# Paced issue of the FAR row gathers on the GpSimd queue in `edge_attention`

A Trainium2 kernel in raw Bass, reviewed for correctness before it was run.

## The reference

~~~python
import numpy as np
import jax
import jax.numpy as jnp
def _softmax(x, axis=-1):
    return jax.nn.softmax(x, axis=axis)
def _gelu(x):
    return jax.nn.gelu(x, approximate=True)
def _silu(x):
    return jax.nn.silu(x)
def _sigmoid(x):
    return jax.nn.sigmoid(x)
def _layernorm(x, axis=-1, eps=1e-05):
    m = jnp.mean(x, axis=axis, keepdims=True)
    v = jnp.var(x, axis=axis, keepdims=True)
    return (x - m) / jnp.sqrt(v + eps)
def _scatter_add(tgt, idx, src, axis=0):
    return tgt.at[idx].add(src)
def _segment_sum(src, seg, n):
    return jax.ops.segment_sum(src, seg, n)
kernel_name = 'mk_gnn_resnorm_d4_gnn_r16_31638f'
def setup_inputs(seed: int=0):
    np.random.seed(seed)
    _w = jnp.asarray
    def _rec_inputs():
        import jax
        import jax.numpy as jnp
        _gk = jax.random.key(seed)
        x = -0.0003713 + 1 * jax.random.normal(jax.random.fold_in(_gk, 1), (6250, 128), jnp.float32)
        src = jax.random.randint(jax.random.fold_in(_gk, 2), (200000,), 0, 6250, jnp.int32)
        dst = jnp.minimum((6250 * jax.random.uniform(jax.random.fold_in(_gk, 3), (200000,)) ** 2.0).astype(jnp.int32), 99999)
        _o = jnp.argsort(dst, stable=True)
        src = src[_o]
        dst = dst[_o]
        return (x, src, dst)
    x, src, dst = _rec_inputs()
    def _L0_gnn_setup():
        import jax, jax.numpy as jnp
        import numpy as np
        N_NODES = 6250
        N_EDGES = 100000
        IN_FEATS = 128
        OUT_FEATS = 128
        key = jax.random.key(seed)
        k1, k2, k3, k4, k5, k6 = jax.random.split(key, 6)
        stdv = 1.0 / np.sqrt(OUT_FEATS)
        h = jax.random.normal(k1, (N_NODES, IN_FEATS), dtype=jnp.float32)
        norm = jax.random.uniform(k2, (N_NODES, 1), dtype=jnp.float32)
        weight = jax.random.uniform(k3, (IN_FEATS, OUT_FEATS), dtype=jnp.float32, minval=-stdv, maxval=stdv)
        bias = jax.random.uniform(k4, (OUT_FEATS,), dtype=jnp.float32, minval=-stdv, maxval=stdv)
        src = jax.random.randint(k5, (N_EDGES,), 0, N_NODES, dtype=jnp.int32)
        dst = jax.random.randint(k6, (N_EDGES,), 0, N_NODES, dtype=jnp.int32)
        return {'h': h, 'norm': norm, 'weight': weight, 'bias': bias, 'src': src, 'dst': dst}
    _L0_gnn_all = _L0_gnn_setup()
    _L0_gnn_in = {k: v for k, v in _L0_gnn_all.items() if k in ('weight', 'bias')}
    del _L0_gnn_all
    def _L1_gnn_setup():
        import jax, jax.numpy as jnp
        import numpy as np
        N_NODES = 6250
        N_EDGES = 100000
        IN_FEATS = 128
        OUT_FEATS = 128
        key = jax.random.key(seed)
        k1, k2, k3, k4, k5, k6 = jax.random.split(key, 6)
        feat = jax.random.normal(k1, (N_NODES, IN_FEATS), dtype=jnp.float32)
        src = jax.random.randint(k2, (N_EDGES,), 0, N_NODES, dtype=jnp.int32)
        dst = jax.random.randint(k3, (N_EDGES,), 0, N_NODES, dtype=jnp.int32)
        gain = float(np.sqrt(2.0))
        limit = gain * float(np.sqrt(6.0 / (IN_FEATS + OUT_FEATS)))
        w_neigh = jax.random.uniform(k4, (OUT_FEATS, IN_FEATS), minval=-limit, maxval=limit, dtype=jnp.float32)
        w_self = jax.random.uniform(k5, (OUT_FEATS, IN_FEATS), minval=-limit, maxval=limit, dtype=jnp.float32)
        b_self = jax.random.uniform(k6, (OUT_FEATS,), minval=-0.05, maxval=0.05, dtype=jnp.float32)
        return {'feat': feat, 'w_neigh': w_neigh, 'w_self': w_self, 'b_self': b_self, 'src': src, 'dst': dst}
    _L1_gnn_all = _L1_gnn_setup()
    _L1_gnn_in = {k: v for k, v in _L1_gnn_all.items() if k in ('w_neigh', 'w_self', 'b_self')}
    del _L1_gnn_all
    def _L2_gnn_setup():
        import jax, jax.numpy as jnp
        import numpy as np
        N_NODES = 6250
        N_EDGES = 100000
        IN_DIM = 128
        OUT_DIM = 128
        key = jax.random.key(seed)
        k_x, k_e, k_w1, k_b1, k_w2, k_b2 = jax.random.split(key, 6)
        x = jax.random.normal(k_x, (N_NODES, IN_DIM), dtype=jnp.float32)
        edge_index = jax.random.randint(k_e, (2, N_EDGES), 0, N_NODES, dtype=jnp.int64)
        s1 = 1.0 / np.sqrt(IN_DIM)
        s2 = 1.0 / np.sqrt(OUT_DIM)
        W1 = jax.random.uniform(k_w1, (IN_DIM, OUT_DIM), minval=-s1, maxval=s1, dtype=jnp.float32)
        b1 = jax.random.uniform(k_b1, (OUT_DIM,), minval=-s1, maxval=s1, dtype=jnp.float32)
        W2 = jax.random.uniform(k_w2, (OUT_DIM, OUT_DIM), minval=-s2, maxval=s2, dtype=jnp.float32)
        b2 = jax.random.uniform(k_b2, (OUT_DIM,), minval=-s2, maxval=s2, dtype=jnp.float32)
        return {'x': x, 'edge_index': edge_index, 'W1': W1, 'b1': b1, 'W2': W2, 'b2': b2}
    _L2_gnn_all = _L2_gnn_setup()
    _L2_gnn_in = {k: v for k, v in _L2_gnn_all.items() if k in ('W1', 'b1', 'W2', 'b2')}
    del _L2_gnn_all
    def _L3_gnn_setup():
        import jax, jax.numpy as jnp
        import numpy as np
        N_NODES = 3125
        N_EDGES = 50000
        D_IN = 128
        D_OUT = 128
        key = jax.random.key(seed)
        ks = jax.random.split(key, 6)
        x = jax.random.normal(ks[0], (N_NODES, D_IN), dtype=jnp.float32)
        edge_index = jax.random.randint(ks[1], (2, N_EDGES), 0, N_NODES, dtype=jnp.int32)
        s1 = 1.0 / np.sqrt(2 * D_IN)
        s2 = 1.0 / np.sqrt(D_IN)
        W1 = jax.random.normal(ks[2], (2 * D_IN, D_IN), dtype=jnp.float32) * s1
        b1 = jnp.zeros((D_IN,), dtype=jnp.float32)
        W2 = jax.random.normal(ks[3], (D_IN, 1), dtype=jnp.float32) * s2
        b2 = jnp.zeros((1,), dtype=jnp.float32)
        Wl = jax.random.normal(ks[4], (D_IN, D_OUT), dtype=jnp.float32) * s2
        bl = jnp.zeros((D_OUT,), dtype=jnp.float32)
        return {'x': x, 'edge_index': edge_index, 'W1': W1, 'b1': b1, 'W2': W2, 'b2': b2, 'Wl': Wl, 'bl': bl}
    _L3_gnn_all = _L3_gnn_setup()
    _L3_gnn_in = {k: v for k, v in _L3_gnn_all.items() if k in ('W1', 'b1', 'W2', 'b2', 'Wl', 'bl')}
    del _L3_gnn_all
    return {'x': x, 'src': src, 'dst': dst, 'L0_gnn_weight': _L0_gnn_in['weight'], 'L0_gnn_bias': _L0_gnn_in['bias'], 'L1_gnn_w_neigh': _L1_gnn_in['w_neigh'], 'L1_gnn_w_self': _L1_gnn_in['w_self'], 'L1_gnn_b_self': _L1_gnn_in['b_self'], 'L2_gnn_W1': _L2_gnn_in['W1'], 'L2_gnn_b1': _L2_gnn_in['b1'], 'L2_gnn_W2': _L2_gnn_in['W2'], 'L2_gnn_b2': _L2_gnn_in['b2'], 'L3_gnn_W1': _L3_gnn_in['W1'], 'L3_gnn_b1': _L3_gnn_in['b1'], 'L3_gnn_W2': _L3_gnn_in['W2'], 'L3_gnn_b2': _L3_gnn_in['b2'], 'L3_gnn_Wl': _L3_gnn_in['Wl'], 'L3_gnn_bl': _L3_gnn_in['bl']}
def reference(x, src, dst, L0_gnn_weight, L0_gnn_bias, L1_gnn_w_neigh, L1_gnn_w_self, L1_gnn_b_self, L2_gnn_W1, L2_gnn_b1, L2_gnn_W2, L2_gnn_b2, L3_gnn_W1, L3_gnn_b1, L3_gnn_W2, L3_gnn_b2, L3_gnn_Wl, L3_gnn_bl):
    import jax
    import jax.numpy as jnp
    def _L0_gnn_ref(h, norm, weight, bias, src, dst):
        import jax, jax.numpy as jnp
        import numpy as np
        N_NODES = 6250
        N_EDGES = 100000
        IN_FEATS = 128
        OUT_FEATS = 128
        h = h @ weight
        h = h * norm
        msg = h[src]
        agg = jax.ops.segment_sum(msg, dst, num_segments=N_NODES)
        out = agg * norm + bias
        return jax.nn.relu(out)
    def _L1_gnn_ref(feat, w_neigh, w_self, b_self, src, dst):
        import jax, jax.numpy as jnp
        import numpy as np
        N_NODES = 6250
        N_EDGES = 100000
        IN_FEATS = 128
        OUT_FEATS = 128
        h = jnp.einsum('ni,oi->no', feat, w_neigh)
        msg = h[src]
        summed = jax.ops.segment_sum(msg, dst, num_segments=N_NODES)
        deg = jax.ops.segment_sum(jnp.ones((src.shape[0],), feat.dtype), dst, num_segments=N_NODES)
        h_neigh = summed / jnp.maximum(deg, 1.0)[:, None]
        rst = jnp.einsum('ni,oi->no', feat, w_self) + b_self + h_neigh
        return rst
    def _L2_gnn_ref(x, edge_index, W1, b1, W2, b2):
        import jax, jax.numpy as jnp
        import numpy as np
        N_NODES = 6250
        N_EDGES = 100000
        IN_DIM = 128
        OUT_DIM = 128
        src, dst = (edge_index[0], edge_index[1])
        agg = jax.ops.segment_sum(x[src], dst, num_segments=N_NODES)
        h = x + agg
        h = jax.nn.relu(h @ W1 + b1)
        return h @ W2 + b2
    def _L3_gnn_ref(x, edge_index, W1, b1, W2, b2, Wl, bl):
        import jax, jax.numpy as jnp
        import numpy as np
        N_NODES = 3125
        N_EDGES = 50000
        D_IN = 128
        D_OUT = 128
        row, col = (edge_index[0], edge_index[1])
        n, d = x.shape
        xc = x[row]
        xn = x[col]
        h = jax.nn.relu(xc @ W1[:d] + xn @ W1[d:] + b1)
        mask = jax.nn.sigmoid(h @ W2 + b2)[:, 0]
        seg_sum = jax.ops.segment_sum(mask, row, num_segments=n)
        w = mask / (seg_sum[row] + 1e-09)
        agg = jax.ops.segment_sum(w[:, None] * xn, row, num_segments=n)
        deg = jax.ops.segment_sum(jnp.ones_like(mask), row, num_segments=n)
        out_emb = jnp.where((deg > 0)[:, None], 0.5 * x + 0.5 * agg, x)
        return jax.nn.relu(out_emb @ Wl + bl)
    edge_index = jnp.stack([src, dst])
    deg = jnp.maximum(jax.ops.segment_sum(jnp.ones(dst.shape, jnp.float32), dst, num_segments=6250), 1.0)
    deg_isqrt = deg ** (-0.5)
    x = _layernorm(x + _L0_gnn_ref(x, deg_isqrt[:, None], L0_gnn_weight, L0_gnn_bias, src, dst), axis=-1)
    x = _layernorm(x + _L1_gnn_ref(x, L1_gnn_w_neigh, L1_gnn_w_self, L1_gnn_b_self, src, dst), axis=-1)
    x = _layernorm(x + _L2_gnn_ref(x, edge_index, L2_gnn_W1, L2_gnn_b1, L2_gnn_W2, L2_gnn_b2), axis=-1)
    x = _layernorm(x + _L3_gnn_ref(x, edge_index, L3_gnn_W1, L3_gnn_b1, L3_gnn_W2, L3_gnn_b2, L3_gnn_Wl, L3_gnn_bl), axis=-1)
    return x
_drawn_inputs = setup_inputs
def setup_inputs(seed=0):
    import zlib
    import numpy as np
    out = dict(_drawn_inputs(seed))
    spreads = {'L3_gnn_b1': (0.0, 0.8), 'L3_gnn_bl': (0.0, 0.1)}
    factors = {'L2_gnn_b1': 4.569, 'L3_gnn_W1': 3.647, 'L3_gnn_W2': 4.023}
    for name, (base, spread) in spreads.items():
        noise = np.random.default_rng([zlib.crc32(name.encode()), seed]).standard_normal(out[name].shape)
        drawn = base * np.exp(spread * noise) if base else spread * noise
        out[name] = jnp.asarray(drawn.astype(out[name].dtype))
    for name, factor in factors.items():
        out[name] = (out[name] * factor).astype(out[name].dtype)
    return out
~~~

## The kernel before

This version passed the check below.

Parts that the change does not touch are left out, as marked.

~~~python
import concourse.bass as bass
from concourse import mybir
from contextlib import ExitStack
F32 = mybir.dt.float32
F16 = mybir.dt.float16
BF16 = mybir.dt.bfloat16
I32 = mybir.dt.int32
U16 = mybir.dt.uint16
ALU = mybir.AluOpType
ACT = mybir.ActivationFunctionType
AX = mybir.AxisListType
P = 128
N_NODES = 6250
N_EDGES = 200000
D = 128
NT = -(-N_NODES // P)
NP = NT * P
SC = 1616
CJ = 13
SCP = CJ * P
K = 16
Q = 4
LANES = 64
BLOCKS = -(-N_EDGES // (P * K))
CC = BLOCKS * K
ROWS = 2 * SC + P
DB = 512
NB = -(-NP // DB)
NQ = NB * NT
LEAST = 3
GROUPS = SC // 4
NEAR = GROUPS // 3
TURNS = 104
PLAN_ROWS = 212
ACT_FROM = 5
SPAN = 8192
REST = N_NODES - (NT - 1) * P
TG = 7
NG = NT // TG
GW = TG * P
# ... lines 41 to 55 left out
def load_columns(nc, m, src, dst):
    WHOLE = N_EDGES // SCP
    PART = N_EDGES - WHOLE * SCP
    NO_SRC, NO_DST = 127 * P, 60 * P
    with ExitStack() as ctx:
        sb = lambda n, s, d: ctx.enter_context(nc.sbuf_tensor(n, s, d))
        sem = lambda n: nc.alloc_semaphore("lc_" + n)
# ... lines 63 to 66 left out
        pss = ctx.enter_context(nc.psum_tensor("src_cols_ps", [P, 4 * 512], F32))
        psd = ctx.enter_context(nc.psum_tensor("dst_cols_ps", [P, 4 * 512], F32))
# ... lines 69 to 83 left out
        @block.gpsimd
        def _(gp):
            ch = Chain(gp, s_const)
            nc.gpsimd.memset(m.ones[:, :], 1.0).then_inc(s_const, 1)
            nc.gpsimd.iota(m.iota512[:, :], pattern=[[1, DB]], base=0, channel_multiplier=0, allow_small_or_imprecise_dtypes=True).then_inc(s_const, 1)
# ... lines 89 to 156 left out
def rank_columns(nc, m):
    PARTS = ((0, 26), (26, 50), (50, 74), (74, BLOCKS))
    SEGS = len(PARTS)
    SB = max(b1 - b0 for b0, b1 in PARTS)
    W = SB * K
    cols = lambda s: slice(PARTS[s][0] * K, PARTS[s][1] * K)
    width = lambda s: (PARTS[s][1] - PARTS[s][0]) * K
    R = 4
    T2 = 64 + NT
    BITS = 7
    with ExitStack() as ctx:
        sb = lambda n, s, d: ctx.enter_context(nc.sbuf_tensor(n, s, d))
        sem = lambda n: nc.alloc_semaphore("rk_" + n)
# ... lines 170 to 183 left out
        ps = ctx.enter_context(nc.psum_tensor("rank_ps", [P, R, 512], F32))
        psc = ctx.enter_context(nc.psum_tensor("tile_count_ps", [P, 512], F32))
        psb = ctx.enter_context(nc.psum_tensor("row_base_ps", [P, 512], F32))
        psr = ctx.enter_context(nc.psum_tensor("row_ps", [P, 512], F32))
# ... lines 188 to 303 left out
def permute_columns(nc, m):
    OWN = 12
    SUB = 14
    SUBS = BLOCKS // SUB
    PAIRS = SUB // 2
    KQ = K // Q
    assert K - OWN == Q and SUBS % 2 == 1 and NT % PAIRS == 0
    with ExitStack() as ctx:
        sb = lambda n, s, d: ctx.enter_context(nc.sbuf_tensor(n, s, d))
        sem = lambda n: nc.alloc_semaphore("pm_" + n)
# ... lines 314 to 324 left out
        ps = ctx.enter_context(nc.psum_tensor("perm_ps", [P, 2, 512], F32))
        psd = ctx.enter_context(nc.psum_tensor("degree_ps", [P, 512], F32))
        psh = ctx.enter_context(nc.psum_tensor("degree_hot_ps", [P, 512], F32))
        s_lane, s_hot, s_step, s_seen, s_begun, s_begun_pe, s_used, s_high, s_full, s_both, s_added, s_counts, s_parts, s_deg, s_v = (
            sem(n) for n in ("lane", "hot", "step", "seen", "begun", "begun_pe", "used", "high", "full", "both", "added", "counts", "parts", "deg", "v"))
        s_put = [sem("put0"), sem("put1")]
        block = ctx.enter_context(nc.Block())
# ... lines 332 to 370 left out
        @block.gpsimd
        def _(gp):
            def send(n, h):
                nc.gpsimd.tensor_tensor(rec[:, h, :], both[:, h, 0, :], both[:, h, 1, :], ALU.add).then_inc(s_added, 1)
                gp.wait_ge(s_added, n + 1)
                gp.sem_inc(s_seen, 1)
                nc.gpsimd.indirect_dma_start(m.rec[h], bass.IndirectOffsetOnAxis(ap=rows[:, h:h + 1], axis=0), rec[:, h, :], None,
                                             compute_op=ALU.add).then_inc(s_put[h], 16)
            for h in (0, 1):
                gp.wait_ge(s_both, h + 3)
                send(h, h)
            with gp.Fori(1, BLOCKS // 2) as i:
                for h in (0, 1):
                    n = i * 2 + h
                    gp.wait_ge(s_both, n + 3)
                    gp.wait_ge(s_put[h], i * 16)
                    gp.sem_inc(s_begun, 1)
                    send(n, h)
            for h in (0, 1):
                gp.wait_ge(s_put[h], BLOCKS // 2 * 16)
        @block.scalar
        def _(act):
# ... lines 393 to 444 left out
def bucket_ranges(nc, m, a):
    NJ = SCP // P
    HALF = 7 * (NQ // 7) // 7 * 4
    with ExitStack() as ctx:
        sb = lambda n, s, d: ctx.enter_context(nc.sbuf_tensor(n, s, d))
        sem = lambda n: nc.alloc_semaphore(n)
# ... lines 451 to 468 left out
        HELD = 4
# ... lines 470 to 475 left out
        psT = ctx.enter_context(nc.psum_tensor("lanes_ps", [P, 4, 512], F32))
        psC = ctx.enter_context(nc.psum_tensor("count_ps", [P, 2, 2, 512], F32))
# ... lines 478 to 480 left out
        scan_dram = nc.dram_tensor("chunk_scans", [2, SCP], F32).ap()
# ... lines 482 to 496 left out
        GIVEN = 2
# ... lines 498 to 522 left out
        @block.gpsimd
        def _(gp):
            nc.gpsimd.iota(m.row_ids[:, :], pattern=[[P, 2]], base=0, channel_multiplier=1, allow_small_or_imprecise_dtypes=True).then_inc(s_iota, 1)
            nc.gpsimd.iota(cid[:, :], pattern=[[P, NJ]], base=0, channel_multiplier=1, allow_small_or_imprecise_dtypes=True).then_inc(s_iota, 1)
            nc.gpsimd.iota(thr[:, :].rearrange("p (b t) -> p b t", t=NT), pattern=[[DB, NB], [SPAN, NT]], base=0, channel_multiplier=0, allow_small_or_imprecise_dtypes=True).then_inc(s_iota, 1)
            for g in range(NG):
                for r in (0, 1):
                    gp.wait_ge(s_part, (1 if g == 0 and r == 0 else 2 + 3 * (g - 1) if r == 0 else 3 * g + 3 if g + 1 < NG else 3 * g + 2))
                    nc.gpsimd.tensor_tensor(scaled[:, g % 2, :, :], scaled[:, g % 2, :, :], part(r, g), ALU.subtract).then_inc(s_rest, 1)
        @block.scalar
# ... lines 533 to 665 left out
def plan_edges(nc, m):
    BLK = [(b, min(P, GROUPS - b)) for b in range(0, GROUPS, P)]
    NB4 = len(BLK)
    with ExitStack() as ctx:
        sb = lambda n, s, d=F32: ctx.enter_context(nc.sbuf_tensor("pl_" + n, s, d))
        sem = lambda n: nc.alloc_semaphore("pl_" + n)
# ... lines 672 to 683 left out
        psv = ctx.enter_context(nc.psum_tensor("pl_values_ps", [P, NB4, 16], F32))
        psf = ctx.enter_context(nc.psum_tensor("pl_far_ps", [P, 512], F32))
        psn = ctx.enter_context(nc.psum_tensor("pl_near_ps", [P, 512], F32))
# ... lines 687 to 701 left out
        @block.gpsimd
        def _(gp):
            gen = dict(allow_small_or_imprecise_dtypes=True)
            nc.gpsimd.iota(ordinal[:, :], pattern=[[1, GROUPS]], base=1, channel_multiplier=0, **gen).then_inc(s_const, 1)
# ... lines 706 to 771 left out
def shared(nc, ctx):
    m = Mem()
    sb = lambda n, s, d: ctx.enter_context(nc.sbuf_tensor(n, s, d))
# ... lines 775 to 787 left out
    m.chunk_lines = nc.dram_tensor("chunk_lines", [5 * CJ, P], F32).ap()
    m.low_rows = nc.dram_tensor("low_rows", [SCP, P], F16).ap()
    m.near_rows = nc.dram_tensor("near_rows", [SCP, P], F16).ap()
    m.plan = nc.dram_tensor("plan_rows", [PLAN_ROWS, 32], I32).ap()
    m.out_deg = sb("out_deg", [P, NQ], F32)
    m.adj = nc.dram_tensor("adjacency", [NQ // 7, P, 7 * DB], F16).ap()
    m.adj32 = nc.dram_tensor("adjacency32", [NQ // 7, P, 7 * DB], F32).ap()
    m.rec = [nc.dram_tensor(f"records{h}", [ROWS, LANES], F32).ap() for h in (0, 1)]
    return m
def for_edges(nc, m, ctx):
    sb = lambda n, s, d: ctx.enter_context(nc.sbuf_tensor(n, s, d))
# ... lines 799 to 801 left out
def sort_edges(nc, m, src, dst):
    with ExitStack() as ctx:
        sb = lambda n, s, d: ctx.enter_context(nc.sbuf_tensor(n, s, d))
# ... lines 805 to 831 left out
def build_adjacency(nc, m, adj, dt, when, name, lhs=None, parts=0):
    with ExitStack() as ctx:
        sb = lambda n, s, d: ctx.enter_context(nc.sbuf_tensor(name + n, s, d))
        sem = lambda n: nc.alloc_semaphore(name + n)
# ... lines 836 to 838 left out
        ps = ctx.enter_context(nc.psum_tensor(name + "adj_ps", [P, TG, 512], F32))
        agg_ps = ctx.enter_context(nc.psum_tensor(name + "agg_ps", [P, 512], F32))
# ... lines 841 to 849 left out
        HALVES = ((0, 4), (4, TG))
        EARLY = 4
# ... lines 852 to 855 left out
        COUNTS = (1 << 20) - 1
# ... lines 857 to 1028 left out
def aggregate(nc, m, adj, lhs, parts, dt, when, name, here=None, earlier=0):
    SLOTS = NG if dt != F32 else 3
    LAST = NP - (NB - 1) * DB
    with ExitStack() as ctx:
        sb = lambda n, s, d: ctx.enter_context(nc.sbuf_tensor(name + n, s, d))
        sem = lambda n: nc.alloc_semaphore(name + n)
        ring = sb("adj_ring", [P, SLOTS, TG * DB], dt)
        ps = ctx.enter_context(nc.psum_tensor(name + "agg_ps", [P, 2, 512], F32))
# ... lines 1037 to 1039 left out
        PAIRS = (NB - 1) // 2
# ... lines 1041 to 1092 left out
EPS = 1e-5
# ... lines 1094 to 1099 left out
class RowNorm:
    def __init__(self, nc, m, ctx, name):
        self.nc, self.m = nc, m
        sb = lambda n, s: ctx.enter_context(nc.sbuf_tensor(name + n, s, F32))
        self.stats, self.mv = sb("bn_stats", [P, TG, 6]), sb("mean_var", [P, NT, 2])
        self.var, self.std, self.rstd, self.off = sb("var_eps", [P, NT]), sb("std", [P, NT]), sb("rstd", [P, NT]), sb("off", [P, NT])
        self.s_var, self.s_std, self.s_rstd = (nc.alloc_semaphore(name + n) for n in ("var", "std", "rstd"))
# ... lines 1107 to 1128 left out
def layer0(nc, m):
    with ExitStack() as ctx:
        sem = lambda n: nc.alloc_semaphore("l0_" + n)
        norm = RowNorm(nc, m, ctx, "l0_")
        t = ctx.enter_context(nc.sbuf_tensor("l0_t", [P, TG, D], F32))
        ps = ctx.enter_context(nc.psum_tensor("l0_ps", [P, 2, 2 * 512], F32))
# ... lines 1135 to 1169 left out
        @block.gpsimd
        def _(gp):
            for g in range(NG):
                gp.wait_ge(s_hi, g + 1)
                nc.gpsimd.tensor_tensor(wide(lo, g), wide(m.xs, g), wide(hi, g), ALU.subtract)
def layer1(nc, m):
    with ExitStack() as ctx:
        sem = lambda n: nc.alloc_semaphore("l1_" + n)
        norm = RowNorm(nc, m, ctx, "l1_")
        t = ctx.enter_context(nc.sbuf_tensor("l1_t", [P, TG, D], F32))
        xt = ctx.enter_context(nc.sbuf_tensor("l1_xt", [P, 2, GW], F32))
        psx = ctx.enter_context(nc.psum_tensor("l1_psx", [P, 2 * 512], F32))
        psn = ctx.enter_context(nc.psum_tensor("l1_psn", [P, 2 * 512], F32))
        pss = ctx.enter_context(nc.psum_tensor("l1_pss", [P, 2, 2 * 512], F32))
# ... lines 1184 to 1225 left out
        @block.gpsimd
        def _(gp):
            for g in range(NG):
                nc.gpsimd.tensor_tensor(wide(m.y, g), wide(m.xs, g), rows(m.b1[:, :]), ALU.add).then_inc(s_xb, 1)
            for g in range(NG):
                gp.wait_ge(s_hi, g + 1)
                nc.gpsimd.tensor_tensor(wide(lo, g), wide(m.xs, g), wide(hi, g), ALU.subtract)
        @block.vector
# ... lines 1234 to 1249 left out
def layer2(nc, m):
    W = 4
    N = -(-NT // W)
# ... lines 1253 to 1256 left out
    with ExitStack() as ctx:
        sb = lambda n, s: ctx.enter_context(nc.sbuf_tensor("l2_" + n, s, F32))
        sem = lambda n: nc.alloc_semaphore("l2_" + n)
        norm = RowNorm(nc, m, ctx, "l2_")
        spare = m.parts[:, 2, :, :].rearrange("p t d -> p (t d)").bitcast(F32)
        ht, gt, xt = (spare[:, k * 2 * W * P:(k + 1) * 2 * W * P].rearrange("p (h w) -> p h w", h=2) for k in range(3))
        psx = ctx.enter_context(nc.psum_tensor("l2_psx", [P, 2, 512], F32))
        psg, pso, psy = (ctx.enter_context(nc.psum_tensor("l2_" + n, [P, 512], F32)) for n in ("psg", "pso", "psy"))
        psu = ctx.enter_context(nc.psum_tensor("l2_psu", [P, W, 2 * D], F32))
        s_v, s_T, s_h, s_g, s_gt, s_mm, s_y, s_xb, s_x, s_back, s_xt, s_uv, s_u, s_kept, s_put = (
            sem(n) for n in ("v", "T", "h", "g", "gt", "mm", "y", "xb", "x", "back", "xt", "uv", "u", "kept", "put"))
        block = ctx.enter_context(nc.Block())
        @block.tensor
        def _(pe):
            def turned(i):
                if i >= 2:
                    pe.wait_ge(s_h, i - 1)
                for k in range(count(i)):
                    ins = nc.tensor.transpose(psx[:, i % 2, k * P:(k + 1) * P], m.xs[:, first(i) + k, :], m.ident[:, :])
                ins.then_inc(s_T, 1)
            def hidden(i):
                pe.wait_ge(s_h, i + 1)
                if i >= 1:
                    pe.wait_ge(s_gt, i)
                w = count(i) * P
                nc.tensor.matmul(psg[:, 0:w], m.w21[:, :], ht[:, i % 2, 0:w], start=True, stop=True).then_inc(s_g, 1)
            def result(i):
                pe.wait_ge(s_gt, i + 1)
                if i >= 1:
                    pe.wait_ge(s_y, i)
                for k in range(count(i)):
                    ins = nc.tensor.matmul(pso[:, k * P:(k + 1) * P], gt[:, i % 2, k * P:(k + 1) * P], m.w22[:, :], start=True, stop=True)
                ins.then_inc(s_mm, 1)
            def turned_back(i):
                pe.wait_ge(s_x, i + 1)
                if i >= 1:
                    pe.wait_ge(s_xt, i)
                for k in range(count(i)):
                    ins = nc.tensor.transpose(psy[:, k * P:(k + 1) * P], m.x_next[:, first(i) + k, :], m.ident[:, :])
                ins.then_inc(s_back, 1)
            def for_edges(i):
                pe.wait_ge(s_xt, i + 1)
                if i >= 1:
                    pe.wait_ge(s_kept, i)
                for k in range(count(i)):
                    ins = nc.tensor.matmul(psu[:, k, :], xt[:, i % 2, k * P:(k + 1) * P], m.w31[:, :, :].rearrange("p a o -> p (a o)"), start=True, stop=True)
                ins.then_inc(s_uv, 1)
            turned(0)
            for i in range(N + 2):
                if i + 1 < N:
                    turned(i + 1)
                if i < N:
                    hidden(i)
                if i >= 2:
                    turned_back(i - 2)
                if i < N:
                    result(i)
                if i >= 2:
                    for_edges(i - 2)
        @block.vector
        def _(dve):
            ch = Chain(dve, s_v)
            def sums(i):
                dve.wait_ge(s_T, i + 1)
                if i >= 2:
                    dve.wait_ge(s_g, i - 1)
                w = count(i) * P
                nc.vector.tensor_tensor(ht[:, i % 2, 0:w], psx[:, i % 2, 0:w], m.agg_t[:, first(i) * P:last(i) * P], ALU.add).then_inc(s_h, 1)
            sums(0)
            for i in range(N + 2):
                if i + 1 < N:
                    sums(i + 1)
                if 1 <= i <= N:
                    norm.inverse(dve, ch, i - 1, first(i - 1), last(i - 1))
                if i < N:
                    dve.wait_ge(s_mm, i + 1)
                    dve.wait_ge(s_xb, i + 1)
                    nc.vector.tensor_tensor(of(m.y, i), pso[:, 0:count(i) * P].rearrange("p (t d) -> p t d", d=D), of(m.y, i), ALU.add).then_inc(s_y, 1)
                    dve.wait_ge(s_y, i + 1)
                    norm.statistics(ch, first(i), last(i))
                if i >= 2:
                    dve.wait_ge(s_uv, i - 1)
                    nc.vector.tensor_tensor(of(m.u, i - 2), psu[:, 0:count(i - 2), 0:D], rows(m.b31[:, :], count(i - 2)), ALU.add).then_inc(s_u, 1)
        @block.scalar
        def _(act):
            for i in range(N + 2):
                if 1 <= i <= N:
                    norm.root(act, i - 1, first(i - 1), last(i - 1))
                if i < N:
                    act.wait_ge(s_g, i + 1)
                    if i >= 2:
                        act.wait_ge(s_mm, i - 1)
                    w = count(i) * P
                    nc.scalar.activation(gt[:, i % 2, 0:w], psg[:, 0:w], ACT.Relu, bias=m.b21[:, 0:1]).then_inc(s_gt, 1)
                if i >= 2:
                    act.wait_ge(s_back, i - 1)
                    if i >= 4:
                        act.wait_ge(s_uv, i - 3)
                    w = count(i - 2) * P
                    nc.scalar.activation(xt[:, i % 2, 0:w], psy[:, 0:w], ACT.Copy).then_inc(s_xt, 1)
                if 1 <= i <= N:
                    norm.apply(act, i - 1, first(i - 1), last(i - 1)).then_inc(s_x, 1)
                if i >= 2:
                    act.wait_ge(s_u, i - 1)
                    nc.scalar.activation(of(m.v, i - 2), psu[:, 0:count(i - 2), D:2 * D], ACT.Copy).then_inc(s_kept, 1)
        @block.gpsimd
        def _(gp):
            for i in range(N):
                nc.gpsimd.tensor_tensor(of(m.y, i), of(m.xs, i), rows(m.b22[:, :], count(i)), ALU.add).then_inc(s_xb, 1)
        @block.sync
        def _(sp):
            for i in range(N):
                nodes = m.table[first(i) * P:last(i) * P, :].rearrange("(t p) w -> p t w", p=P)
                sp.wait_ge(s_x, i + 1)
                sp.wait_ge(s_kept, i + 1)
                sp.dma_start(nodes, of(m.vx, i).rearrange("p t c d -> p t (c d)")).then_inc(s_put, 16)
            sp.wait_ge(s_put, N * 16)
def edge_attention(nc, m):
    G = 4
    FAR, NEARBY, KINDS = (0, 1), 2, (0, 1, 2)
    AW = D + 1
    ROW = 2 * D
    with ExitStack() as ctx:
        sb = lambda n, s, d: ctx.enter_context(nc.sbuf_tensor("ea_" + n, s, d))
        sem = lambda n: nc.alloc_semaphore("ea_" + n)
        lo16 = sb("src_low", [P, SCP], F16)
        ramp = sb("ramp", [P, P, G], F16)
        steps = sb("steps", [1, 2, 32], I32)
        row_s = sb("row_stage", [P, 2, 2, G], I32)
        spare = m.x_last[:, :, :].rearrange("p t d -> p (t d)")
        GOT, NEAR = 4 * G * (ROW + 4), G * (D + 4)
        got = spare[:, 0:GOT].rearrange("p (h g k w) -> p h g k w", h=2, g=2, k=G)
        lo = sb("low_rows", [P, 2, 3, G * P], F16)
        rel = sb("near_rows", [P, 2, G * P], F16)
        hot = sb("onehot", [P, 2, 3, P, G], F16)
        hot_t = sb("onehot_t", [P, 3, G, P], F32)
        hot_d = spare[:, GOT + NEAR:GOT + NEAR + 2 * G * P].rearrange("p (a k e) -> p a k e", a=2, k=G)
        tail = lambda t: t[:, SCP:SCP + 3 * G * D].rearrange("p (g k d) -> p g k d", g=3, k=G)
        hot_m = tail(m.slot_dst)
        near_x = spare[:, GOT:GOT + NEAR].rearrange("p (k w) -> p k w", k=G)
        z = tail(m.slot_src)
        dot = sb("dot", [P, 3, G], F32)
        mask = sb("mask", [P, 3, G], F32)
        psz = ctx.enter_context(nc.psum_tensor("ea_psz", [P, 2, G, D], F32))
        psv = ctx.enter_context(nc.psum_tensor("ea_psv", [P, G, 2, D], F32))
        psa = ctx.enter_context(nc.psum_tensor("ea_psa", [P, 2, G, 256], F32))
        row_of = m.slot_dst[:, 0:SCP].bitcast(I32)
        s_v, s_ones, s_rows, s_near_x, s_add, s_seen, s_seen_sp, s_seen_dve, s_seen_pe, s_read, s_read_pe = (
            sem(n) for n in ("v", "ones", "rows", "near_x", "add", "seen", "seen_sp", "seen_dve", "seen_pe", "read", "read_pe"))
        s_hot_t, s_u, s_z, s_dot, s_mask, s_hot, s_hot_m, s_agg = (
            [sem(f"{n}{g}") for g in KINDS] for n in ("hot_t", "u", "z", "dot", "mask", "hot", "hot_m", "agg"))
        s_steps, s_low = ([sem(f"{n}{h}") for h in (0, 1)] for n in ("steps", "low"))
        s_got = [[sem(f"got{h}{g}") for g in FAR] for h in (0, 1)]
        block = ctx.enter_context(nc.Block())
        def load(eng, h, c0, n):
            return nc.values_load_multi_w_load_instructions(steps[0:1, h, c0:c0 + n], engines=(eng.engine,), min_val=0, max_val=SC + G,
                                                            skip_runtime_bounds_check_because="the plan holds tiles and columns")[1]
        def tile_at(v, top=NT - 1):
            return nc.s_assert_within(v, 0, top, skip_runtime_bounds_check_because="a tile's number")
        def trips(eng):
            return eng.value_load(m.pairs[0:1, 0:1], min_val=2, max_val=TURNS)
        def turns(eng, step, first=(0, 1), after=None):
            for t in first:
                step(t, t, 0, t)
            end = trips(eng)
            with eng.Fori(1, end) as i:
                for h in (0, 1):
                    step(i * 2 + h, h, i, 2 + h)
            if after:
                after(end)
        @block.gpsimd
        def _(gp):
            def step(t, h, i, seen):
                for g in FAR:
                    gp.wait_ge(s_rows, t * 2 + (g + 1))
                    if seen >= 2:
                        gp.wait_ge(s_agg[g], t - 1)
                    gp.sem_inc(s_seen, 1)
                    for k in range(G):
                        nc.gpsimd.indirect_dma_start(got[:, h, g, k, 0:ROW], None, m.table, bass.IndirectOffsetOnAxis(ap=row_s[:, h, g, k:k + 1], axis=0)).then_inc(s_got[h][g], 16)
            nc.gpsimd.iota(ramp[:, :, :], pattern=[[1, P], [0, G]], base=0, channel_multiplier=0, allow_small_or_imprecise_dtypes=True).then_inc(s_ones, 1)
            turns(gp, step)
        @block.sync
        def _(sp):
            def fetch_steps(row, slot):
                sp.dma_start(steps[0:1, slot, :], m.plan[bass.ds(row, 1), :]).then_inc(s_steps[slot], 16)
            def fetch_rows(slot, h):
                base = load(sp, slot, 28, 4)
                for g in KINDS:
                    c = nc.s_assert_within(base[g], 0, SC, skip_runtime_bounds_check_because="the plan holds columns")
                    sp.dma_start(lo[:, h, g, :], m.low_rows[bass.ds(c, G), :].rearrange("(o a) b -> o (a b)", o=1).broadcast_to([P, G * P])).then_inc(s_low[h], 16)
                sp.dma_start(rel[:, h, :], m.near_rows[bass.ds(c, G), :].rearrange("(o a) b -> o (a b)", o=1).broadcast_to([P, G * P])).then_inc(s_low[h], 16)
            def step(t, h, i, seen):
                sp.wait_ge(s_steps[1 - h], i * 16 + (16 + 16 * h))
                sp.sem_inc(s_seen_sp, 1)
                if seen >= 1:
                    for g in KINDS:
                        sp.wait_ge(s_hot_t[g], t)
                sp.sem_inc(s_seen_sp, 1)
                fetch_rows(1 - h, 1 - h)
                sp.wait_ge(s_read, t + 1)
                sp.sem_inc(s_seen_sp, 1)
                if seen >= 1:
                    sp.wait_ge(s_read_pe, t)
                sp.sem_inc(s_seen_sp, 1)
                fetch_steps(t + 2, h)
            fetch_steps(0, 0)
            fetch_steps(1, 1)
            sp.wait_ge(s_steps[0], 16)
            fetch_rows(0, 0)
            turns(sp, step)
        @block.vector
        def _(dve):
            ch = Chain(dve, s_v)
            nc.vector.memset(m.acc[:, :, :], 0.0)
            dve.sem_inc(s_add, 16)
            nc.vector.memset(near_x[:, :, :], 1.0)
            nc.vector.memset(got[:, :, :, :, ROW:ROW + 4], 1.0).then_inc(s_ones, 1)
            nc.vector.tensor_copy(lo16[:, :], m.slot_src[:, 0:SCP])
            ai = m.slot_dst[:, SCP:2 * SCP].bitcast(I32)
            ch(nc.vector.tensor_copy(ai, m.slot_dst[:, 0:SCP]))
            ch(nc.vector.tensor_scalar(ai, ai, SPAN - 1, None, ALU.bitwise_and))
            ch(nc.vector.tensor_scalar(row_of, ai, float(NP - 1), None, ALU.min))
            dve.wait_ge(s_ones, 2)
            def stage_rows(base, h):
                for g in FAR:
                    c = nc.s_assert_within(base[g], 0, SC, skip_runtime_bounds_check_because="the plan holds columns")
                    nc.vector.tensor_copy(row_s[:, h, g, :], row_of[:, bass.ds(c, G)]).then_inc(s_rows, 1)
            def one_hots(base, t, h, seen):
                for g in KINDS:
                    if seen >= 1:
                        dve.wait_ge(s_hot_m[g], t)
                    c = nc.s_assert_within(base[g], 0, SC, skip_runtime_bounds_check_because="the plan holds columns")
                    nc.vector.tensor_tensor(hot[:, h, g, :, :], lo16[:, bass.ds(c, G)].unsqueeze(1).broadcast_to([P, P, G]), ramp[:, :, :], ALU.is_equal).then_inc(s_hot[g], 1)
            def transposed(g, h, t=None):
                flat = lambda x: x.rearrange("p k e -> p (k e)")
                ins = nc.vector.tensor_scalar(flat(hot_t[:, g, :, :]), lo[:, h, g, :], m.row_ids[:, 0:1], None, ALU.is_equal)
                if g == NEARBY:
                    for a in (0, 1):
                        ins = nc.vector.tensor_scalar(flat(hot_d[:, a, :, :]), rel[:, h, :], m.row_ids[:, a:a + 1], None, ALU.is_equal)
                ins.then_inc(s_hot_t[g], 1)
            def add(t, g, k, tile, home, seen):
                if k == 0:
                    dve.wait_ge(s_agg[g], t)
                if seen >= 2 or g or k:
                    dve.wait_ge(s_add, t * 12 + (g * G + k + 4))
                dst = m.acc[:, bass.ds(tile_at(tile), 1), :].rearrange("p o w -> p (o w)")
                ins = nc.vector.tensor_tensor(dst, dst, psa[:, home, k, 0:AW], ALU.add)
                ins.then_inc(s_add, 1)
            def step(t, h, i, seen):
                dve.wait_ge(s_steps[1 - h], i * 16 + (16 + 16 * h))
                dve.sem_inc(s_seen_dve, 1)
                v = load(dve, 1 - h, 16, 16)
                dve.sem_inc(s_read, 1)
                base = v[12:15]
                stage_rows(base, 1 - h)
                one_hots(base, t, 1 - h, seen)
                for g in KINDS:
                    adds = [lambda k=k: add(t, g, k, v[4 * g + k], (h + 1 + g) % 2, seen) for k in range(G)] if seen >= 1 else [lambda: None] * G
                    dve.wait_ge(s_u[g], t + 1)
                    if g in FAR:
                        dve.wait_ge(s_got[h][g], i * (16 * G) + 16 * G)
                        nc.vector.tensor_tensor(z[:, g, :, :], psz[:, g, :, :], got[:, h, g, :, 0:D], ALU.add).then_inc(s_z[g], 1)
                        adds[0]()
                        dve.wait_ge(s_z[g], t + 1)
                    else:
                        adds[0]()
                        dve.wait_ge(s_near_x, t + 1)
                    if seen >= 1:
                        dve.wait_ge(s_mask[g], t)
                    for k in range(G):
                        score = z[:, g, k, :] if g in FAR else psv[:, k, 0, :]
                        ins = nc.vector.scalar_tensor_tensor(z[:, g, k, :], score, 0.0, m.w32[:, :], ALU.max, ALU.mult, accum_out=dot[:, g, k:k + 1])
                        if k == G - 1:
                            ins.then_inc(s_dot[g], 1)
                        if k in (0, 2):
                            adds[1 + k // 2]()
                    if g == 0:
                        dve.wait_ge(s_low[1 - h], i * 64 + (64 + 64 * h))
                    transposed(g, 1 - h, t)
                    adds[3]()
            def after(end):
                dve.wait_ge(s_steps[1], end * 16 + 16)
                dve.sem_inc(s_seen_dve, 1)
                v = load(dve, 1, 16, 16)
                for g in KINDS:
                    for k in range(G):
                        add(end * 2, g, k, v[4 * g + k], (1 + g) % 2, 2)
                dve.wait_ge(s_add, end * 24 + 16)
                dve.sem_inc(s_seen_dve, 1)
            dve.wait_ge(s_steps[0], 16)
            base = load(dve, 0, 28, 4)
            dve.sem_inc(s_read, 1)
            stage_rows(base, 0)
            one_hots(base, 0, 0, 0)
            dve.wait_ge(s_low[0], 64)
            for g in KINDS:
                transposed(g, 0)
            turns(dve, step, after=after)
        @block.tensor
        def _(pe):
            def lookups(t, g, tiles, first, seen):
                pe.wait_ge(s_hot_t[g], t + 1)
                if seen >= 1:
                    pe.wait_ge((s_dot if g == NEARBY else s_z)[g], t)
                of = lambda table, v: table[:, bass.ds(v, 1), :].rearrange("p o w -> p (o w)")
                if g == NEARBY:
                    if seen >= 1:
                        pe.wait_ge(s_near_x, t)
                    for k in range(G):
                        near = [tile_at(first[k], NT - 2) + a for a in (0, 1)]
                        pair = lambda a: m.vx[:, bass.ds(near[a], 1), :, :].rearrange("p o c d -> p (o c d)")
                        nc.tensor.matmul(psv[:, k, :, :].rearrange("p c d -> p (c d)"), hot_d[:, 0, k, :], pair(0), start=True, stop=False)
                        nc.tensor.matmul(psv[:, k, 0, :], hot_t[:, g, k, :], of(m.u, tile_at(tiles[k])), start=False, stop=False)
                        ins = nc.tensor.matmul(psv[:, k, :, :].rearrange("p c d -> p (c d)"), hot_d[:, 1, k, :], pair(1), start=False, stop=True)
                    ins.then_inc(s_u[g], 1)
                else:
                    for k in range(G):
                        ins = nc.tensor.matmul(psz[:, g, k, :], hot_t[:, g, k, :], of(m.u, tile_at(tiles[k])), start=True, stop=True)
                    ins.then_inc(s_u[g], 1)
            def sums(t, g, h, home, seen):
                pe.wait_ge(s_hot_m[g], t)
                if seen >= 2 or g == NEARBY:
                    pe.wait_ge(s_add, t * 12 + 4 * g)
                for k in range(G):
                    what = near_x[:, k, 0:AW] if g == NEARBY else got[:, h, g, k, D:D + AW]
                    ins = nc.tensor.matmul(psa[:, home, k, 0:AW], hot_m[:, g, k, :], what, start=True, stop=True)
                ins.then_inc(s_agg[g], 1)
            def step(t, h, i, seen):
                pe.wait_ge(s_steps[1 - h], i * 16 + (16 + 16 * h))
                pe.sem_inc(s_seen_pe, 1)
                v = load(pe, 1 - h, 0, 16)
                pe.sem_inc(s_read_pe, 1)
                for g in KINDS:
                    lookups(t, g, v[4 * g:4 * g + 4], v[12:16], seen)
                    if seen >= 1:
                        sums(t, g, 1 - h, (h + 1 + g) % 2, seen)
            def after(end):
                for g in KINDS:
                    sums(end * 2, g, 1, (1 + g) % 2, 2)
            turns(pe, step, after=after)
        @block.scalar
        def _(act):
            def step(t, h, i, seen):
                for g in KINDS:
                    if g == NEARBY:
                        act.wait_ge(s_u[g], t + 1)
                        if seen >= 1:
                            act.wait_ge(s_agg[g], t)
                        nc.scalar.activation(near_x[:, :, 0:D], psv[:, :, 1, :], ACT.Copy).then_inc(s_near_x, 1)
                    act.wait_ge(s_dot[g], t + 1)
                    nc.scalar.activation(mask[:, g, :], dot[:, g, :], ACT.Sigmoid, bias=m.b32[:, 0:1]).then_inc(s_mask[g], 1)
                    act.wait_ge(s_mask[g], t + 1)
                    act.wait_ge(s_hot[g], t + 1)
                    if seen >= 1:
                        act.wait_ge(s_agg[g], t)
                    for k in range(G):
# ... lines 1614 to 1617 left out
def finish(nc, m, out):
    with ExitStack() as ctx:
        sb = lambda n, s: ctx.enter_context(nc.sbuf_tensor("fi_" + n, s, F32))
        sem = lambda n: nc.alloc_semaphore("fi_" + n)
# ... lines 1622 to 1625 left out
        psx = ctx.enter_context(nc.psum_tensor("fi_psx", [P, 2, 2 * 512], F32))
        pso = ctx.enter_context(nc.psum_tensor("fi_pso", [P, 2, 2 * 512], F32))
# ... lines 1628 to 1709 left out
def program(nc, a, out):
    with ExitStack() as ctx:
# ... lines 1712 to 1714 left out
        sb = lambda n, s: ctx.enter_context(nc.sbuf_tensor(n, s, F32))
        m.parts = ctx.enter_context(nc.sbuf_tensor("parts", [P, 3, NT, P], U16))
# ... lines 1717 to 1725 left out
        def with_y(step, *args):
            with nc.sbuf_tensor(step.__name__ + "_y", [P, NT, D], F32) as y:
# ... lines 1728 to 1731 left out
        here = [ctx.enter_context(nc.semaphore(f"adj_here{g}")) for g in range(NG)]
# ... lines 1733 to 1747 left out
        m.table = nc.dram_tensor("edge_table", [NP, 2 * D], F32).ap()
# ... lines 1749 to 1754 left out
def kernel(x, src, dst, L0_gnn_weight, L0_gnn_bias, L1_gnn_w_neigh, L1_gnn_w_self, L1_gnn_b_self, L2_gnn_W1, L2_gnn_b1,
# ... lines 1756 to 1765 left out
    a = {n: nc.dram_tensor(n, v.shape, mybir.dt.from_np(v.dtype), kind="ExternalInput").ap() for n, v in arrays.items()}
    out = nc.dram_tensor("out", (N_NODES, D), F32, kind="ExternalOutput").ap()
# ... lines 1768 to 1771 left out
~~~

## The change

The change limits how many indirect gathers from `m.table` the GpSimd queue has outstanding. Before each gather, the queue waits on the completion count of the gather issued two places earlier. That gather may lie in the same group, in the previous `g`, in the other half `h`, or in the previous loop trip. About two gathers are then in flight, and the consumers' waits stay as they were.

~~~diff
--- before.py
+++ after.py
@@ -1432,8 +1432,17 @@
                     if seen >= 2:
                         gp.wait_ge(s_agg[g], t - 1)
                     gp.sem_inc(s_seen, 1)
                     for k in range(G):
+                        if k >= 2:
+                            gp.wait_ge(s_got[h][g], i * (16 * G) + 16 * (k - 1))
+                        elif g:
+                            gp.wait_ge(s_got[h][0], i * (16 * G) + 16 * (G - 1 + k))
+                        elif h:
+                            gp.wait_ge(s_got[0][1], i * (16 * G) + 16 * (G - 1 + k))
+                        elif seen >= 2:
+                            gp.wait_ge(s_got[1][1], i * (16 * G) + 16 * (k - 1))
+                        gp.sem_inc(s_seen, 1)
                         nc.gpsimd.indirect_dma_start(got[:, h, g, k, 0:ROW], None, m.table, bass.IndirectOffsetOnAxis(ap=row_s[:, h, g, k:k + 1], axis=0)).then_inc(s_got[h][g], 16)
             nc.gpsimd.iota(ramp[:, :, :], pattern=[[1, P], [0, G]], base=0, channel_multiplier=0, allow_small_or_imprecise_dtypes=True).then_inc(s_ones, 1)
             turns(gp, step)
         @block.sync
~~~

## The check

The check is the build for the chip, then a run in the instruction-level simulator with its race detector on. The run must end, and the outputs must be finite and agree with the reference within bounds. The ways it can end:

A. it passes
B. a data race: two accesses to the same memory (SBUF, PSUM or DRAM) that nothing orders, a PSUM bank conflict among them
C. a semaphore race: a wait that different increments can meet, or an increment or clear that is not ordered with a wait and can change what the wait sees
D. deadlock or hang: instructions wait on each other for ever, whether the build finds the cycle, the simulator stops, or the run times out
E. NaN or inf turns up in an output or on the way
F. wrong values: finite, but they differ from the reference by more than the check allows
G. a read of memory that was never written or still holds another tile's data, or an access out of bounds
H. the build refuses the kernel: no space, an operand or instruction that the hardware rules do not allow, or a check of the builder such as low-precision accumulation
I. the chip stops the program with an error

## The review, before the run

**What changed.** Only the GpSimd stream of `edge_attention` changes. Destinations, offsets and increments of the gathers are the same. New are a wait and a `gp.sem_inc(s_seen, 1)` before each gather.

**Counts.** Each group `(h, g)` issues four gathers, each adding 16 to `s_got[h][g]`. The semaphore therefore stands at `i*64` when its group starts in trip `i`, and at `i*64+64` when it ends.
- `k=2` and `k=3` wait on their own semaphore for `i*64+16` and `i*64+32`.
- `g=1`, `k=0,1` wait on `s_got[h][0]` for `i*64+48` and `i*64+64`.
- `h=1, g=0` waits on `s_got[0][1]` for `i*64+48` and `i*64+64`.
- `h=0, g=0` with `seen >= 2` waits on `s_got[1][1]` for `i*64-16` and `i*64`. With `i >= 1` these are the third and fourth gather of the previous trip.
- In the two peeled turns `i` is 0, so the values are 16, 32, 48 and 64. Turn 0 with `g=0`, `k<2` waits for nothing.

**Deadlock.** Every awaited count comes from gathers already issued earlier on the same queue. They depend on no later instruction, so no cycle appears. No threshold exceeds what has been issued.

**Buffers.** `got[:, h, g]` is still protected from reuse by `gp.wait_ge(s_agg[g], t - 1)`. `row_s` is still read after `s_rows`. DVE still waits for the full `i * (16 * G) + 16 * G`, and PE reads `got` behind that chain. Data order is no weaker than before, and values, shapes and PSUM use are untouched.

**Semaphore range and build.** `s_seen` gains eight per turn, roughly 2,000 in all, below the 6,656 that `s_got` already reaches at 104 trips. The new waits are plain affine expressions of `i`, the form already in use. Each new wait is followed by its own `sem_inc`.

**Least trusted: the partial counts.** Take `h=0, g=0, i=0`. Gathers `k=0` and `k=1` are issued with no wait between them, and both increment `s_got[0][0]`. Then `k=2` executes `gp.wait_ge(s_got[0][0], 16)`.
- Either gather can supply that 16. On the chip, so can a mixture of engine completions from both.
- The wait is meant to say that `k=0` has landed, but it does not identify which gather landed.
- The same holds at `k=3`: 32 can come from `k=0` plus `k=1`, or from one of those plus `k=2`.
- It holds again at each `k=0` wait for 48, where two gathers of the awaited group may be outstanding.
- Only the `k=1` waits for a group's full 64 are unambiguous.

The Trainium skill's "DMA: Bandwidth & Descriptors" says that DMAs on one queue do not complete in order. It also says that two in flight on one semaphore can fill each other's count, and asks for one semaphore per in-flight slot. Issue order on GpSimd therefore does not close this.

The visible surrounding code avoids the pattern.
- `s_steps`, `s_low` and `s_put` in `permute_columns` are split by half.
- `s_low` takes four DMAs but is awaited only at multiples of 64.
- The old code awaited `s_got` only at multiples of 64, when no later group on it could have been issued.

The new waits are the first here to stop part-way through a batch of DMAs sharing a semaphore. No data depends on which gather met the wait, so values should remain right. A detector that checks whether a wait has a unique set of increments would still object, at the first turn's `k=2`. The remaining way to pass is a detector that treats one SWDGE queue as completing in order, or that ignores ambiguous pacing waits.

**Chances.** A 24%, B 4%, C 65%, D 3%, E 0.5%, F 1%, G 0.5%, H 1.5%, I 0.5%.

Forecast: C

## The result

The version failed with a semaphore race.

~~~text
SemaphoreRace: Pool (I-20054) waits for semaphore $146 ea_got00 >= 16, which can be met by Pool (I-20048) (incremented it to 16) and also by Pool (I-20052) (incremented it to 32): on hardware the wait may pass after either.
~~~

## The repair

A later version passed the same check. Against the failing version:

~~~diff
--- before.py
+++ after.py
@@ -1400,19 +1400,19 @@
         psz = ctx.enter_context(nc.psum_tensor("ea_psz", [P, 2, G, D], F32))
         psv = ctx.enter_context(nc.psum_tensor("ea_psv", [P, G, 2, D], F32))
         psa = ctx.enter_context(nc.psum_tensor("ea_psa", [P, 2, G, 256], F32))
         row_of = m.slot_dst[:, 0:SCP].bitcast(I32)
         s_v, s_ones, s_rows, s_near_x, s_add, s_seen, s_seen_sp, s_seen_dve, s_seen_pe, s_read, s_read_pe = (
             sem(n) for n in ("v", "ones", "rows", "near_x", "add", "seen", "seen_sp", "seen_dve", "seen_pe", "read", "read_pe"))
         s_hot_t, s_u, s_z, s_dot, s_mask, s_hot, s_hot_m, s_agg = (
             [sem(f"{n}{g}") for g in KINDS] for n in ("hot_t", "u", "z", "dot", "mask", "hot", "hot_m", "agg"))
         s_steps, s_low = ([sem(f"{n}{h}") for h in (0, 1)] for n in ("steps", "low"))
-        s_got = [[sem(f"got{h}{g}") for g in FAR] for h in (0, 1)]
+        s_got = [[[sem(f"got{h}{g}{k}") for k in range(G)] for g in FAR] for h in (0, 1)]
         block = ctx.enter_context(nc.Block())
         def load(eng, h, c0, n):
             return nc.values_load_multi_w_load_instructions(steps[0:1, h, c0:c0 + n], engines=(eng.engine,), min_val=0, max_val=SC + G,
                                                             skip_runtime_bounds_check_because="the plan holds tiles and columns")[1]
         def tile_at(v, top=NT - 1):
             return nc.s_assert_within(v, 0, top, skip_runtime_bounds_check_because="a tile's number")
         def trips(eng):
             return eng.value_load(m.pairs[0:1, 0:1], min_val=2, max_val=TURNS)
         def turns(eng, step, first=(0, 1), after=None):
@@ -1428,27 +1428,27 @@
         def _(gp):
             def step(t, h, i, seen):
                 for g in FAR:
                     gp.wait_ge(s_rows, t * 2 + (g + 1))
                     if seen >= 2:
                         gp.wait_ge(s_agg[g], t - 1)
                     gp.sem_inc(s_seen, 1)
                     for k in range(G):
                         if k >= 2:
-                            gp.wait_ge(s_got[h][g], i * (16 * G) + 16 * (k - 1))
+                            gp.wait_ge(s_got[h][g][k - 2], i * 16 + 16)
                         elif g:
-                            gp.wait_ge(s_got[h][0], i * (16 * G) + 16 * (G - 1 + k))
+                            gp.wait_ge(s_got[h][0][G - 2 + k], i * 16 + 16)
                         elif h:
-                            gp.wait_ge(s_got[0][1], i * (16 * G) + 16 * (G - 1 + k))
+                            gp.wait_ge(s_got[0][1][G - 2 + k], i * 16 + 16)
                         elif seen >= 2:
-                            gp.wait_ge(s_got[1][1], i * (16 * G) + 16 * (k - 1))
+                            gp.wait_ge(s_got[1][1][G - 2 + k], i * 16)
                         gp.sem_inc(s_seen, 1)
-                        nc.gpsimd.indirect_dma_start(got[:, h, g, k, 0:ROW], None, m.table, bass.IndirectOffsetOnAxis(ap=row_s[:, h, g, k:k + 1], axis=0)).then_inc(s_got[h][g], 16)
+                        nc.gpsimd.indirect_dma_start(got[:, h, g, k, 0:ROW], None, m.table, bass.IndirectOffsetOnAxis(ap=row_s[:, h, g, k:k + 1], axis=0)).then_inc(s_got[h][g][k], 16)
             nc.gpsimd.iota(ramp[:, :, :], pattern=[[1, P], [0, G]], base=0, channel_multiplier=0, allow_small_or_imprecise_dtypes=True).then_inc(s_ones, 1)
             turns(gp, step)
         @block.sync
         def _(sp):
             def fetch_steps(row, slot):
                 sp.dma_start(steps[0:1, slot, :], m.plan[bass.ds(row, 1), :]).then_inc(s_steps[slot], 16)
             def fetch_rows(slot, h):
                 base = load(sp, slot, 28, 4)
                 for g in KINDS:
@@ -1518,19 +1518,20 @@
                 v = load(dve, 1 - h, 16, 16)
                 dve.sem_inc(s_read, 1)
                 base = v[12:15]
                 stage_rows(base, 1 - h)
                 one_hots(base, t, 1 - h, seen)
                 for g in KINDS:
                     adds = [lambda k=k: add(t, g, k, v[4 * g + k], (h + 1 + g) % 2, seen) for k in range(G)] if seen >= 1 else [lambda: None] * G
                     dve.wait_ge(s_u[g], t + 1)
                     if g in FAR:
-                        dve.wait_ge(s_got[h][g], i * (16 * G) + 16 * G)
+                        for k in range(G):
+                            dve.wait_ge(s_got[h][g][k], i * 16 + 16)
                         nc.vector.tensor_tensor(z[:, g, :, :], psz[:, g, :, :], got[:, h, g, :, 0:D], ALU.add).then_inc(s_z[g], 1)
                         adds[0]()
                         dve.wait_ge(s_z[g], t + 1)
                     else:
                         adds[0]()
                         dve.wait_ge(s_near_x, t + 1)
                     if seen >= 1:
                         dve.wait_ge(s_mask[g], t)
                     for k in range(G):
~~~

## Why

**The fault.** All four gathers of a group `(h, g)` incremented one semaphore, through `.then_inc(s_got[h][g], 16)`. The change then put waits inside that batch: `gp.wait_ge(s_got[h][g], i * (16 * G) + 16 * (k - 1))`.

**Arithmetic of the message.** `ea_got00` is `s_got[0][0]`, and the awaited value is 16.
- On the GpSimd queue, the `k >= 2` branch asks for `i*64 + 16` at `k=2` and `i*64 + 32` at `k=3`.
- The `g=1` branch asks this semaphore for `i*64 + 48` and `i*64 + 64`.
- DVE asks it for `i*64 + 64`.

Only `h=0, g=0, k=2` with `i=0`, the first peeled turn, gives 16. That wait is I-20054.

**Order of events.** In that turn the queue issues the gather for `k=0`, which the tool counts as bringing the semaphore to 16 (I-20048). With `seen` at 0 no wait stands before `k=1`, so that gather follows at once and is counted to 32 (I-20052). Then comes the wait for 16.

Both gathers may be outstanding at that point. The wait is placed to mean that `k=0` has finished, but `k=1` finishing first also supplies 16. Being issued in order on one queue does not settle which finishes first, and the tool says so: "on hardware the wait may pass after either".

**Other waits of the same shape.** The wait at `k=3` for 32 and the waits at `k=0` for `i*64 + 48` (and `i*64 - 16` in the loop) also stop part-way through a batch. The run reports one wait only, so whether each of these would be reported is not shown. The waits for a full 64 need all four gathers and leave no choice.

**What the repair does.** Three groups of lines belong together.
- `s_got = [[[sem(f"got{h}{g}{k}") for k in range(G)] for g in FAR] for h in (0, 1)]` with `.then_inc(s_got[h][g][k], 16)` gives each slot its own semaphore. It gains one 16 per trip.
- The pacing waits name the one gather meant, for example `gp.wait_ge(s_got[h][g][k - 2], i * 16 + 16)`. The next increment of that semaphore belongs to a gather issued in the next trip, behind this wait on the same queue. So exactly one increment can meet it. The loop case `gp.wait_ge(s_got[1][1][G - 2 + k], i * 16)` names the previous trip's gather in the same way.
- DVE's single wait for 64 becomes four waits for `i * 16 + 16`. The message does not accuse the old DVE wait; it changes because the semaphore it used no longer exists.

No line of the repair is idle. The `gp.sem_inc(s_seen, 1)` before each gather stays as the failing version had it, so it was not the cause.

**Cure or silence.** The repair cures the ambiguity: each wait now states that a particular gather has completed. No wrong value was at stake in the lines shown, because the new waits guard only the pace of issue. Consumers still waited for all four gathers, and slot reuse was still held by `gp.wait_ge(s_agg[g], t - 1)`.

**Not settled.** No run compares values for the failing version. The version before passed the check without pacing; nothing shown says what pacing gains.

## On a chip

On a chip the wait could pass with neither gather complete, since increments from both can add up to 16, so a third gather could start while two are still running; this rests on the Trainium skill's "DMA: Bandwidth & Descriptors", which says that two DMAs in flight on one semaphore can fill each other's count. By the code, the harm would stop at the pacing: DVE's wait for the full 64 and the wait on `s_agg` still order every use of `got`, so no wrong data is expected (not run).

## The review in hindsight

The review was right and named the very wait reported: "A detector that checks whether a wait has a unique set of increments would still object, at the first turn's `k=2`."

The deciding step was to ask which increments could meet each new threshold, instead of stopping at whether the threshold would be reached: "The wait is meant to say that `k=0` has landed, but it does not identify which gather landed." It set this against the older waits on `s_got` and `s_low`, which stopped only at multiples of 64, and that comparison showed what was new in the change.

It also kept apart the ambiguity and the data, finding that "No data depends on which gather met the wait", and so did not slide to wrong values or a data race.

## What to carry to other kernels

When a wait is added part-way through a batch of DMAs that share a semaphore, list every DMA on that semaphore that may be outstanding at the wait. If more than one can supply the count, the wait says nothing about a particular one, even when all were issued from one queue. Give each DMA that must be told apart its own semaphore, or wait only for the total of the batch, and in either case check that no later DMA on that semaphore can be issued while the awaited ones may still be outstanding. A pacing wait that protects no data is held to the same rule by the race detector.
